# A change to a kernel

A Trainium2 kernel in raw Bass. Each change is traced through the code before it is run; then its result is given, and at the end why.

## The inputs

From the reference program:

~~~python
kernel_name = 'mk_conv_preact_d2_conv_nchw32_f63137'
_drawn_inputs = setup_inputs
def setup_inputs(seed: int = 0):
    np.random.seed(seed)
    _w = jnp.asarray
    def _rec_inputs():
        import jax
        import jax.numpy as jnp
        _gk = jax.random.key(seed)
        x = 7.22e-05 + 1 * jax.random.normal(jax.random.fold_in(_gk, 1), (4, 32, 256, 256), jnp.float32)
        return x
    x = _rec_inputs()
    def _L0_conv_setup():
        import jax, jax.numpy as jnp
        import numpy as np
        PI = np.pi
        EPS_A = 0.0001
        def _frft_1d(x, a):
            a = jnp.clip(a, EPS_A, 2.0 - EPS_A)
            N = x.shape[-1]
            x = jnp.fft.ifftshift(x, axes=-1)
            alpha = a * PI / 2.0
            tan_a2 = jnp.tan(a * PI / 4.0)
            sin_a = jnp.sin(alpha)
            n = jnp.arange(N, dtype=jnp.float32) - N // 2
            c1 = jnp.exp(-1j * PI * n ** 2 * tan_a2 / N)
            c2 = jnp.exp(-1j * PI * n ** 2 / (N * sin_a))
            y = jnp.fft.ifft(jnp.fft.fft(x * c1, axis=-1) * c2, axis=-1)
            y = y * c1 / jnp.sqrt(jnp.abs(sin_a) + 1e-12)
            return jnp.fft.fftshift(y, axes=-1)
        def _frft2d(x, ax, ay):
            y = _frft_1d(x, ay)
            y = jnp.swapaxes(_frft_1d(jnp.swapaxes(y, -1, -2), ax), -1, -2)
            return y
        key = jax.random.key(seed)
        kx, = jax.random.split(key, 1)
        B, C, H, W = (4, 32, 256, 256)
        x = jax.random.normal(kx, (B, C, H, W), dtype=jnp.float32)
        alpha = jnp.float32(0.5)
        w = jnp.zeros((C, 2 * C), dtype=jnp.float32)
        w = w.at[jnp.arange(C), jnp.arange(C)].set(1.0)
        return {'x': x, 'alpha': alpha, 'w': w}
    _L0_conv_all = _L0_conv_setup()
    _L0_conv_in = {k: v for k, v in _L0_conv_all.items() if k in ('alpha', 'w', )}
    del _L0_conv_all
    def _L1_conv_setup():
        import jax, jax.numpy as jnp
        import numpy as np
        key = jax.random.key(seed)
        k1, k2 = jax.random.split(key)
        x = jax.random.normal(k1, (8, 32, 252, 252), dtype=jnp.float32)
        weight = jax.random.normal(k2, (32, 32, 5, 5), dtype=jnp.float32)
        return {'x': x, 'weight': weight}
    _L1_conv_all = _L1_conv_setup()
    _L1_conv_in = {k: v for k, v in _L1_conv_all.items() if k in ('weight', )}
    del _L1_conv_all
    return {
        "x": x,
        "L0_conv_alpha": _L0_conv_in["alpha"],
        "L0_conv_w": _L0_conv_in["w"],
        "L1_conv_weight": _L1_conv_in["weight"],
    }
def setup_inputs(seed=0):
    import zlib
    import numpy as np
    out = dict(_drawn_inputs(seed))
    spreads = {}
    factors = {}
    for name, (base, spread) in spreads.items():
        noise = np.random.default_rng([zlib.crc32(name.encode()), seed]).standard_normal(out[name].shape)
        drawn = base * np.exp(spread * noise) if base else spread * noise
        out[name] = jnp.asarray(drawn.astype(out[name].dtype))
    for name, factor in factors.items():
        out[name] = (out[name] * factor).astype(out[name].dtype)
    return out
~~~

## The kernel

This version passes the check below. Parts that the changes do not touch are left out, as marked.

~~~python
from contextlib import ExitStack
import numpy as np
import concourse.bass as bass
from concourse import mybir
P = 128
F32 = mybir.dt.float32
F16 = mybir.dt.float16
I32 = mybir.dt.int32
ALU = mybir.AluOpType
ACT = mybir.ActivationFunctionType
AX_X = mybir.AxisListType.X
PI = float(np.float32(np.pi))
# ... lines 13 to 15 left out
TWO_PI_A = 6.28125
TWO_PI_B = float(np.float32(2 * np.pi - TWO_PI_A))
TWO_PI_C = float(np.float32(2 * np.pi - TWO_PI_A - np.float64(np.float32(2 * np.pi - TWO_PI_A))))
# ... lines 19 to 24 stand in the diff
    B, C, H, W = x.shape
    Q = P // C
# ... lines 27 to 64 stand in the diff
        quadm = sb("quadm", [P, P])
        ones = sb("ones", [P, P])
        tiny = sb("tiny", [P, 1])
# ... lines 68 to 70 left out
        res = sb("res", [P, 4, 2, W])
# ... lines 72 to 74 left out
        convw_raw = sq[:, :].rearrange("p a b c w -> p (a b c w)")[:, 0:3 * KT * P]\
# ... lines 76 to 82 left out
        outs = sb("outs", [P, 2, 2, W])
        ang_s = sb("ang_s", [P, 3, 3])
        sc = sb("sc", [P, 16])
        bst1 = sb("bst1", [P, C, 6])
        mv1 = sb("mv1", [P, NPAIR, 2])
        gn1 = sb("gn1", [P, 6, NPAIR])
        bst2 = sb("bst2", [P, NBLK, 6])
        gn2 = sb("gn2", [P, 16])
# ... lines 91 to 96 left out
        S = {n: ctx.enter_context(nc.semaphore(n)) for n in names}
        raw_in = [S["raw_in0"], S["raw_in1"]]
        res_in = [S[f"res_in{i}"] for i in range(4)]
        x1_out = [S[f"x1_out{i}"] for i in range(4)]
        st_in = [S["st_in0"], S["st_in1"]]
        first_in = [S["first_in0"], S["first_in1"]]
        cv_out = [S["cv_out0"], S["cv_out1"]]
        x_rows = x.rearrange("b c (k p) w -> b p c k w", p=P)
        x_stat = x.rearrange("b c (p r) w -> b p c (r w)", p=P)
# ... lines 106 to 114 stand in the diff
        class Pair:
            def __init__(self, p, j, c, k):
                self.p, self.j, self.c, self.k = p, j, c, k
        def walk(eng, step, n, start, ahead):
            for u, pair in ((0, Pair(0, 0, 0, 0)), (1, None), (2, Pair(1, 1, 0, 0))):
                start(u)
                step(u, u, pair)
            with eng.Fori(0, 3) as i:
                for q in range(4):
                    step(4 * i + (q + 3), (q + 3) % 4,
                         Pair(4 * i + (q + 2), q % 2, 2 * i + (1 + q // 2), (1 + q // 2) % 2))
            for u in range(15, n + 3):
                ahead(u - 15)
                step(u, u % 4, {HALF - 1: Pair(HALF - 2, 0, HALF // 2 - 1, 1), HALF + 1: Pair(HALF - 1, 1, HALF // 2 - 1, 1)}.get(u))
# ... lines 129 to 143 stand in the diff
                return pair.c + (HALF // 2 * self.h + 1)
            def ended(self, u, pair):
                if not self.conv:
# ... lines 147 to 168 left out
        GCOL = ((0, 0, EW), (3 * EW, 1, OW))
        def gcol_part(j):
            base, first, n = GCOL[j]
            part = parts[:, j, :].rearrange("p (i n) -> p i n", i=2)[:, :, first:first + n]
# ... lines 173 to 178 left out
        block = ctx.enter_context(nc.Block())
        @block.sync
        def _(sp):
# ... lines 182 to 194 left out
            def load_raw(hf, g, k, free=False):
                if not free:
                    wait(sp, "raw_n", hf.pairs + g - 1)
                sp.dma_start(raw[:, k, :, :, :], x_rows[bass.ds(hf.b, 1), :, bass.ds(2 * g, 2), :, :]
                             .rearrange("b p c k w -> (b p) c k w")).then_inc(raw_in[k], 16)
            sp.wait_ge(S["primed"], 1)
            for g in range(C // 4):
                if g >= 2:
                    wait(sp, "st1_done", 4 * (g - 1))
                sp.dma_start(four_channels(g % 2), x_stat[0, :, 4 * g:4 * g + 4, :]).then_inc(first_in[g % 2], 16)
# ... lines 205 to 245 stand in the diff
                load_raw(hf, 0, 0, free=True)
            def ahead(hf, k):
                if hf and k in (1, 2):
                    load_raw(hf, k + 1, k - 1)
            def half(hf):
# ... lines 251 to 255 left out
                        load_raw(hf, 2 * i + (k + 4), k)
                if hf.h == 0 and hf.conv:
                    start_conv(b - 1)
# ... lines 259 to 265 stand in the diff
                    if e is not None:
                        load_chunk(b - 1, e)
                    if hf.stat(u) is not None:
                        load_stats(b + 1, u - 3)
# ... lines 270 to 279 stand in the diff
                            store_out(b - 1, c, k)
                    if isinstance(u, int) and u == 2 and after(hf):
                        pre(after(hf))
                walk(sp, step, hf.n, lambda k: None, lambda k: ahead(after(hf), k))
            def last():
# ... lines 285 to 287 left out
                with sp.Fori(0, HALF // 2 - 1) as i:
                    for e, buf in enumerate((x1t, x1t_more)):
                        load_chunk(B - 1, 2 * i + (e + 2), buf, 2)
                        for k in range(2):
                            store_out(B - 1, 2 * i + e, k)
                for e in (HALF - 2, HALF - 1):
# ... lines 294 to 300 stand in the diff
            batches(sp, half, last)
        @block.gpsimd
        def _(pool):
# ... lines 304 to 307 left out
            nc.gpsimd.memset(Gmid[:, :], 0.0).then_inc(S["setup_p"], 1)
            pool.wait_ge(S["gcol_hi"], 1)
            for j in range(2):
                part, hi, lo = gcol_part(j)
                ins = nc.gpsimd.tensor_tensor(lo, part, hi, ALU.subtract)
            ins.then_inc(S["gcol_lo"], 1)
# ... lines 314 to 332 left out
            def half(hf):
# ... lines 334 to 341 left out
                def step(u, s, pair):
                    if hf.has(u):
                        n = hf.blocks(u)
                        pool.wait_ge(S["sq_done"], hf.first + u + 1)
                        nc.gpsimd.tensor_tensor(sq[:, s % 2, 0, 0:n], sq[:, s % 2, 0, 0:n], sq[:, s % 2, 1, 0:n], ALU.add)\
                            .then_inc(S["sum_done"], 1)
                    if hf.has(u - 1):
                        v, t, m = u - 1, (s + 3) % 4, hf.blocks(u - 1)
                        pool.wait_ge(S["rec_done"], hf.first + v + 1)
                        nc.gpsimd.tensor_tensor(ang[:, t, 0:m], trf[:, t, 0:m, 0, :], sq[:, t % 2, 0, 0:m], ALU.mult)\
                            .then_inc(S["u_done"], 1)
                    if hf.has(u):
                        pool.wait_ge(S["r_done"], hf.first + u + 1)
                        nc.gpsimd.tensor_tensor(sq[:, s % 2, 0, 0:n], sq[:, s % 2, 1, 0:n], mag[:, s, 0:n], ALU.add)\
                            .then_inc(S["d_done"], 1)
                    e = hf.next_chunk(pair, 0)
                    if e is not None:
                        chunk_differences(hf.b - 1, e)
                    e = hf.next_chunk(pair, 1)
                    if e is not None:
                        chunk_lo(hf.b - 1, e, 1 - pair.k)
# ... lines 363 to 377 left out
        def _(act):
            A = nc.scalar
# ... lines 380 to 384 left out
            for j in range(2):
                part, hi, lo = gcol_part(j)
                ins = A.copy(hi, part)
            ins.then_inc(S["gcol_hi"], 1)
            act.wait_ge(S["gcol_lo"], 1)
            for j in range(2):
                _, hi, lo = gcol_part(j)
                for im, to in zip((hi[:, 1, :], lo[:, 1, :]), minus_im(j)):
                    ins = A.activation(to, im, ACT.Copy, scale=-1.0)
# ... lines 394 to 397 left out
            def root_of_variance2(cb):
                act.wait_ge(S["gn2_v"], cb * 4 + 3)
                A.activation(gn2[:, 5:6], gn2[:, 4:5], ACT.Sqrt).then_inc(S["gn2_a"], 1)
            def pair_hi(hf, g, k):
                wait(act, "raw_n", hf.pairs + g + 1)
                A.copy(split[:, k, 0], fold[:, k % 2]).then_inc(S["raw_hi"], 1)
            def normalise(hf, g, k):
                act.wait_ge(S["link1"], (hf.b + 1) * LINKS1)
                act.wait_ge(raw_in[k], (hf.pairs + g) * 8 + (16 - 8 * k))
                A.activation(raw[:, k, 1], raw[:, k, 1], ACT.Identity, bias=gn1[:, 5, bass.ds(g, 1)],
                             scale=gn1[:, 4, bass.ds(g, 1)]).then_inc(S["norm_done"], 1)
            def chunk_hi(cb, e, k, buf=x1t):
                act.wait_ge(S["xc_dif"], cb * HALF + e + 1)
# ... lines 411 to 417 stand in the diff
                if hf and k == 0:
                    normalise(hf, 0, 0)
                    normalise(hf, 1, 1)
                    pair_hi(hf, 0, 0)
                if hf and k == 1:
                    pair_hi(hf, 1, 1)
                if hf and k == 2:
                    normalise(hf, 2, 0)
# ... lines 426 to 433 stand in the diff
                    pair_hi(hf, g + AHEAD, (k + AHEAD) % 4)
                    if not isinstance(g, int) or g + AHEAD + 1 < NPAIR:
                        normalise(hf, g + (AHEAD + 1), (k + AHEAD + 1) % 2)
# ... lines 437 to 466 left out
                def step(u, s, pair):
                    c = hf.ended(u, pair)
                    if c is not None:
                        rows_out(hf.b - 1, c, 1)
                    if hf.has(u):
                        n = hf.blocks(u)
                        act.wait_ge(S["s2_mm"], hf.first + u + 1)
                        k = 2 * (s % 2)
                        A.copy(odd[:, s % 2, 0:n, :], psum[:, k:k + n, 2 * EW:512])
                        A.copy(trf[:, s, 0:n, :, 0:EW:EW - 1], psum[:, k:k + n, 0:2 * EW]
                               .rearrange("p j (i w) -> p j i w", i=2)[:, :, :, 0:EW:EW - 1]).then_inc(S["odd_done"], 1)
                    angle(u, s)
                    e = hf.next_chunk(pair, 1)
                    if e is not None:
                        chunk_hi(hf.b - 1, e, 1 - pair.k)
                    roots(u, s)
                    if pair is not None and hf.conv and pair.j:
                        rows_out(hf.b - 1, pair.c + HALF // 2 * hf.h, 0)
                def start(k):
                    if k == 2 and hf.h == 1 and hf.stats:
                        root_of_variance1(hf.b + 1)
# ... lines 488 to 504 left out
        def _(dve):
            V = nc.vector
            chain = [0]
            def link(ins):
                chain[0] += 1
                ins.then_inc(S["link"], 1)
                dve.wait_ge(S["link"], chain[0])
# ... lines 512 to 539 left out
            link(V.reciprocal(sc[:, 4:5], acc[:, 2:3]))
            link(V.tensor_tensor(sc[:, 5:6], acc[:, 1:2], sc[:, 4:5], ALU.mult))
            link(V.tensor_scalar(sc[:, 6:7], acc[:, 0:1], float(W), None, ALU.mult))
# ... lines 543 to 549 stand in the diff
            link(V.tensor_scalar(th[:, 0:2], th[:, 0:2], sc[:, 5:6], 1.0 / W, ALU.mult, ALU.mult))
            link(V.tensor_scalar(th[:, 4:260], th[:, 4:260], sc[:, 5:6], 1.0 / W, ALU.mult, ALU.mult))
            link(V.tensor_scalar(th[:, 2:4], th[:, 2:4], sc[:, 7:8], None, ALU.mult))
# ... lines 553 to 560 left out
            V.tensor_scalar(kk, kk, -1.0, HALF_PI, ALU.mult, ALU.add).then_inc(S["setup_v"], 1)
# ... lines 562 to 564 left out
            for t in range(2):
                for k in range(2):
                    V.tensor_scalar(kern[:, t, k, 0:256], dft[:, t, k, :], cos_[:, 2 + k:3 + k], None, ALU.mult)
                    ins = V.tensor_scalar(kern[:, t, k, 256:512], dft[:, t, k, :], sc[:, 10 + k:11 + k], None, ALU.mult)
# ... lines 569 to 580 left out
            for j, (t0, t1, ur, ui, gr, gi) in enumerate(work):
                V.tensor_scalar(t0, psum[:, j, 0:256], sc[:, 12 + j // 2:13 + j // 2], None, ALU.mult)
                ins = V.tensor_scalar(t1, psum[:, j, 0:256], sc[:, 14 + j // 2:15 + j // 2], None, ALU.mult)
            link(ins)
            for j, (t0, t1, ur, ui, gr, gi) in enumerate(work):
                V.scalar_tensor_tensor(ur, psum[:, j, 256:512], sc[:, 14 + j // 2:15 + j // 2], t0, ALU.mult, ALU.add)
                ins = V.scalar_tensor_tensor(ui, psum[:, j, 256:512], sc[:, 12 + j // 2:13 + j // 2], t1,
                                             ALU.mult, ALU.subtract)
            link(ins)
            for t0, t1, ur, ui, gr, gi in work:
# ... lines 591 to 593 left out
                ins = V.tensor_tensor(t0, ur, rs, ALU.mult)
            link(ins)
            for t0, t1, ur, ui, gr, gi in work:
                V.tensor_tensor(gr, gr, t1, ALU.add)
                ins = V.tensor_tensor(gi, gi, t0, ALU.subtract)
            ins.then_inc(S["parts_done"], 1)
            dve.wait_ge(S["parts_done"], 1)
# ... lines 601 to 616 stand in the diff
                    dve.wait_ge(st_in[k], (b - 1) * (16 * NPAIR) + 16 * p + 16)
                    V.bn_stats(bst1[:, bass.ds(2 * p + k, 1), :].rearrange("p c s -> p (c s)"), stat_in[:, k, :])\
                        .then_inc(S["st1_done"], 1)
            def link1(ins, b, n):
                ins.then_inc(S["link1"], 1)
                dve.wait_ge(S["link1"], b * LINKS1 + n)
            mean, var, w0, w1 = (gn1[:, n, :] for n in range(4))
            def spread1(b):
                dve.wait_ge(S["st1_done"], (b + 1) * C + PRIME["st1_done"])
                V.memset(gn1[:, 2:4, :], 0.0)
                for g in range(NPAIR):
                    ins = V.bn_aggr(mv1[:, g, :], bst1[:, 2 * g:2 * g + 2, :].rearrange("p c s -> p (c s)"))
                ins.then_inc(S["st1_v"], 1)
            def mean1(b):
# ... lines 631 to 633 left out
                V.tensor_tensor(w0, w0, w0, ALU.mult).then_inc(S["st1_v"], 1)
            def scale1(b):
# ... lines 636 to 641 left out
                link1(V.reciprocal(w0, w1), b, 3)
                link1(V.tensor_tensor(w0, w0, var, ALU.mult), b, 4)
# ... lines 644 to 650 stand in the diff
            mean1(0)
            scale1(0)
            def link2(ins, b, n):
                ins.then_inc(S["link2"], 1)
                dve.wait_ge(S["link2"], b * LINKS2 + n)
            def fold_pair(hf, g, k):
                dve.wait_ge(S["link1"], (hf.b + 1) * LINKS1)
                dve.wait_ge(raw_in[k], (hf.pairs + g) * 8 + (16 - 8 * k))
                V.tensor_scalar(raw[:, k, 0], raw[:, k, 0], gn1[:, 4, bass.ds(g, 1)], gn1[:, 5, bass.ds(g, 1)],
                                ALU.mult, ALU.add).then_inc(S["norm_own"], 1)
                wait(dve, "raw_lo", hf.pairs + g - 1)
# ... lines 662 to 668 left out
                V.tensor_copy(e[:, :, :, 0].rearrange("p f n -> p n f"), a[:, :, 0:P + 1:P]).then_inc(S["raw_n"], 1)
# ... lines 670 to 672 left out
            def normalise_x1(cb, e, buf=x1t, loads=None):
                dve.wait_ge(S["xc_in" if buf is x1t else "xc_more_in"], (cb * HALF + e + 1 if loads is None else loads) * 16)
                V.tensor_scalar(buf[:, 0:CB, 1:1 + W], buf[:, 0:CB, 1:1 + W], gn2[:, 11:12], gn2[:, 12:13],
                                ALU.mult, ALU.add).then_inc(S["xc_pad"], 1)
                dve.wait_ge(S["xc_pad"], cb * HALF + e + 1)
# ... lines 678 to 681 left out
            def add_middle(cb, c):
                dve.wait_ge(S["cv_mm"], cb * (3 * HALF) + 3 * c + 2)
                for k in range(2):
                    wait(dve, "cv_part", cb * NOUT + 2 * c + (k + 1))
                    V.scalar_tensor_tensor(outs[:, k], psum[:, 6, :].rearrange("p (j w) -> p j w", j=2), gn2[:, 9:10],
# ... lines 687 to 699 stand in the diff
                dve.wait_ge(S["gn2_v"], b * 4 + 2)
                V.scalar_tensor_tensor(gn2[:, 4:5], sums2[:, 2:3], EPS, gn2[:, 3:4], ALU.add, ALU.add)\
                    .then_inc(S["gn2_v"], 1)
# ... lines 703 to 727 stand in the diff
                V.tensor_scalar(convw[:, 0], convw_raw[:, :, :, :], gn2[:, 14:15], None, ALU.mult)\
                    .then_inc(S["w_ready"], 1)
                wait(dve, "w_ready", b * 2 + 1)
                V.scalar_tensor_tensor(convw[:, 1], convw_raw[:, :, :, :], gn2[:, 14:15], convw[:, 0],
                                       ALU.mult, ALU.subtract).then_inc(S["w_ready"], 1)
            def half(hf):
# ... lines 734 to 743 stand in the diff
                        product_lo(2 * g + e, (2 * k + e) % 4)
                parts = {1: mean2, 3: var2, 4: scale2, 5: factor2} if hf.h == 0 and hf.conv else {}
# ... lines 746 to 760 left out
                def step(u, s, pair):
                    c = hf.ended(u, pair)
                    if c is not None:
                        add_middle(b - 1, c)
                    if hf.has(u):
                        n, k = hf.blocks(u), 2 * (s % 2)
                        dve.wait_ge(S["odd_done"], hf.first + u + 1)
                        ev = psum[:, k:k + n, 0:2 * EW].rearrange("p j (i w) -> p j i w", i=2)[:, :, :, 1:EW - 1]
                        od = odd[:, s % 2, 0:n, :].rearrange("p j (i w) -> p j i w", i=2)
                        V.tensor_tensor(trf[:, s, 0:n, :, 1:EW - 1], ev, od, ALU.add)
                        V.tensor_tensor(trf[:, s, 0:n, :, W - 1:EW - 1:-1], ev, od, ALU.subtract).then_inc(S["y_free"], 1)
                    if hf.has(u - 1):
                        v, t, m = u - 1, (s + 3) % 4, hf.blocks(u - 1)
                        d = sq[:, t % 2, 0, 0:m]
                        dve.wait_ge(S["d_done"], hf.first + v + 1)
                        V.reciprocal(d, d).then_inc(S["rec_done"], 1)
                    if hf.has(u - 2):
                        v, t, m = u - 2, (s + 2) % 4, hf.blocks(u - 2)
                        dve.wait_ge(S["sgn_done"], hf.first + v + 1)
                        V.scalar_tensor_tensor(ang[:, t, 0:m], ang[:, t, 0:m], float(np.pi / 4), trf[:, t, 0:m, 1, :],
# ... lines 781 to 792 stand in the diff
                        for e in range(m):
                            V.bn_stats(bst2[:, bass.ds(2 * v + (e + 2 * HALF * hf.h), 1), :].rearrange("p c s -> p (c s)"),
                                       res[:, t, e, :]).then_inc(S["st2_done"], 1)
                    if hf.stat(u) is not None:
                        pair_stats(b + 1, u - 3)
                    e = hf.next_chunk(pair, 0)
                    if e is not None:
                        normalise_x1(b - 1, e)
                def start(k):
                    if hf.h == 1 and hf.stats:
                        (spread1, mean1, scale1)[k](b + 1)
# ... lines 804 to 820 left out
        def _(pe):
            T = nc.tensor
            pe.wait_ge(S["g_ready"], 1)
            for j, r, tables in ((0, 0, (0,)), (1, 0, (1,)), (2, 1, (0, 1))):
                terms = [(t, k) for t in tables for k in range(2)]
                for t, k in terms:
                    ins = T.matmul(psum[:, j, :], dft[:, t, k, P * r:P * r + P], kern[:, t, k, :],
                                   start=(t, k) == terms[0], stop=(t, k) == terms[-1])
            ins.then_inc(S["setup_mm"], 1)
            def sum1(b, n):
# ... lines 831 to 834 left out
                else:
                    T.matmul(sums1_sq, ones[:, :], gn1[:, 2, :], start=True, stop=True).then_inc(S["st1_p"], 1)
            def sum2(cb, n):
                pe.wait_ge(S["gn2_v"], cb * 4 + (1, 2, 4)[n])
                to, by, of = ((sums2[:, 0:2], quadm, gn2[:, 0:2]), (sums2[:, 2:3], quadm, gn2[:, 7:8]),
# ... lines 840 to 846 stand in the diff
                wait(pe, "xc_lo", cb * HALF + chunk + 1)
                passes = [(kx, xt, wt) for kx in range(KT) for xt, wt in ((0, 0), (1, 0), (0, 1))]
                cut = len(passes) // 2
                for n, mine in ((0, passes), (1, passes[:cut])) if j == 0 else ((1, passes[cut:]), (2, passes)):
                    if n == 0:
                        wait(pe, "cv_part", cb * NOUT + 2 * chunk - 1)
                    if n == 1 and j == 0:
                        wait(pe, "cv_free", cb * NOUT + 2 * chunk)
                    if n == 2:
                        wait(pe, "cv_part", cb * NOUT + 2 * chunk)
                    blocks = (slice(0, 6, 5), slice(1, 4, 2), slice(2, 5, 2))[n]
                    for kx, xt, wt in mine:
                        ins = T.matmul(psum[:, 5 + n, :], convw[:, wt, (0, 2, 1)[n], kx, :],
                                       conv_in[:, k, xt, blocks, 4 - kx:4 - kx + W],
                                       start=(kx, xt, wt) == passes[0], stop=(kx, xt, wt) == passes[-1])
# ... lines 862 to 869 stand in the diff
                    first = not isinstance(hf.first, int) or hf.first > 0
                    if first and s == 0:
                        wait(pe, "y_free", hf.first)
                    if first and s == 2:
                        pe.wait_ge(S["x1_done"], hf.first)
                    if s >= 2 and hf.conv:
                        wait(pe, "cv_free", (b - 1) * NOUT + HALF * hf.h)
                    if sums is not None:
                        sum2(b - 1, sums)
                    for f in range(2):
# ... lines 880 to 882 left out
                        for kb in range(NB):
                            for xt, gt in ((0, 0), (0, 1), (1, 0)):
                                ins = T.matmul(psum[:, 2 * s + f, :].rearrange("p (i r) -> p i r", i=2)[:, :, 0:R],
# ... lines 886 to 928 left out
                def step(u, s, pair):
                    if isinstance(u, int) and u == 0:
                        wait(pe, "s1_free", hf.chans + C)
                    def part():
                        if pair is not None and hf.conv:
                            conv_part(b - 1, pair.c + HALF // 2 * hf.h, pair.k, pair.j)
                    early = isinstance(u, int) and u in (0, HALF + 1)
                    if early:
                        part()
                    if hf.has(u):
                        transform(u, s, hf.blocks(u))
                    if hf.has(u - 3):
                        mix(u - 3, (s + 1) % 4, hf.blocks(u - 3))
                    if not early:
                        part()
                def start(k):
                    if k and hf.h == 1 and hf.stats:
                        sum1(b + 1, k - 1)
# ... lines 947 to 958 left out
def kernel(**inputs):
# ... lines 960 to 963 left out
    B, C, H, W = x.shape
    Q = P // C
    w0 = np.asarray(inputs["L0_conv_w"])
    w1 = np.asarray(inputs["L1_conv_weight"])
    KT = w1.shape[-1]
# ... lines 969 to 985 stand in the diff
    frq = (n - W // 2).astype(np.float64) ** 2
    grid_sq = np.concatenate([pos.reshape(2, P).T, frq.reshape(2, P).T, np.tile(pos, (P, 1))], axis=1).astype(np.float32)
# ... lines 988 to 996 left out
    args.append(nc.dram_tensor("x1_dram", (B, P, H // Q + 1, W), f32, kind="Internal").ap())
# ... lines 998 to 1000 left out
~~~

## The check

Each version is built for the chip and then run in the instruction-level simulator with its race detector on. The run must end, and the outputs must be finite and agree with the reference within bounds. A version can fail by a data race, a semaphore race, a deadlock, NaN or inf, wrong values, a read of memory that it has not written, or a refusal by the build. The simulator fills memory that was never written with NaN and refuses most reads of bytes that still belong to an earlier tile.

## Change 1, to the kernel above

~~~diff
--- before.py
+++ after.py
@@ -19,6 +19,7 @@
 ROUND = 12582912.0
 X_SCALE = 64.0
 G_SCALE = 4096.0
+ROW_SCALE = 64.0
 W_SCALE = 128.0
 EPS = 1e-5
 def frft_conv_kernel(nc, x, alpha, grid_sq, dft_cos, dft_sin, mix_w, conv_w, tap, quad_mean, out, x1_dram):
@@ -27,38 +28,38 @@
     NPAIR = C // 2
     NB = H // P
     EW, OW = W // 2 + 1, W // 2 - 1
-    NBLK = H // Q + 1
-    NUNIT = NBLK // 2 + 1
+    NBLK = H // Q
+    NUNIT = NBLK // 2
     HALF = NUNIT // 2
-    ROWS = (HALF * 2 * Q, HALF * 2 * Q + Q)
-    RMAX = ROWS[1]
-    EXT = H + 4
+    R = HALF * 2 * Q
     WP = W + 4
     KT = 5
     NOUT = H // Q // 2
     AHEAD = 3
     LINKS1 = 10
-    LINKS2 = 15
+    LINKS2 = 14
+    RES_IN = (19, 16, 16, 16)
+    X1_OUT = (14, 8, 8, 10)
     CB = 5
-    assert P == Q * C and NB == 2 and NBLK == 65 and NUNIT == 33 and NOUT == 2 * HALF
+    assert P == Q * C and NB == 2 and NBLK == 64 and NUNIT == 32 and NOUT == 2 * HALF
     with ExitStack() as ctx:
         def sb(name, shape, dt=F32):
             return ctx.enter_context(nc.sbuf_tensor(name, shape, dt))
         psum = ctx.enter_context(nc.psum_tensor("psum", [P, 8, 512], F32))
-        arena = sb("arena", [P, 8 * RMAX * C // 2])
+        arena = sb("arena", [P, 8 * R * C // 2])
         Zflat = arena[:, :].bitcast(F16).rearrange("p (l n) -> p l n", l=8)
-        Z = arena[:, :].bitcast(F16).rearrange("p (t k r c) -> p t k r c", t=2, k=4, c=C)
+        Z = arena[:, :].bitcast(F16).rearrange("p (t k j c q) -> p t k j c q", t=2, k=4, c=C, q=Q)
         dft = arena[:, 0:1024].rearrange("p (s k m) -> p s k m", s=2, k=2)
         kern = arena[:, 1024:3072].rearrange("p (s k n) -> p s k n", s=2, k=2)
         part_tmp = arena[:, 3072:6144].rearrange("p (i n) -> p i n", n=256)
         parts = arena[:, 6144:7680].rearrange("p (j n) -> p j n", j=3)
         g_sum = arena[:, 7680:8192]
         grid = arena[:, 8192:8712].rearrange("p (i n) -> p i n", i=2)
-        Zmid = sb("Zmid", [P, RMAX * C], F16)
-        Grow = sb("Grow", [P, 2, NB, 2, EXT], F16)
+        Zmid = sb("Zmid", [P, R * C], F16)
+        Grow = sb("Grow", [P, 2, NB, 2, H], F16)
         Gcol = sb("Gcol", [P, 2, 3 * (EW + OW)], F16)
         Gmid = sb("Gmid", [P, 2 * EW], F16)
-        neg_mid = sb("neg_mid", [1, 2, EW], F16)
+        mid = sb("mid", [1, 2, 3, EW], F16)
         mixw = sb("mixw", [P, 2, P])
         convw = sb("convw", [P, 2, 3, KT, P], F16)
         tapm = sb("tapm", [P, 2, P])
@@ -106,9 +107,12 @@
         sums1 = psum[:, 4, 192:192 + 2 * NPAIR]
         sums1_sq = psum[:, 4, 224:224 + NPAIR]
         sums2 = psum[:, 5, 240:244]
-        def rows_of(s, n):
-            return psum[:, 2 * s:2 * s + 2, :].rearrange("p j (i r) -> p (j i) r", i=2)[:, :, 0:n]
-        PRIME = {"raw_n": 2, "raw_lo": 2, "s1_free": 4, "y_free": 2, "cv_free": 2, "cv_part": 2, "cv_out0": 64, "cv_out1": 64,
+        def rows_of(s):
+            return psum[:, 2 * s:2 * s + 2, :].rearrange("p f (i r) -> p (f i) r", i=2)[:, :, 0:R]\
+                .rearrange("p k (j q) -> p k j q", q=Q)
+        def z_rows(t, c):
+            return Z[:, t, :, :, bass.ds(c, 1), :].rearrange("p k j c q -> p k j (c q)")
+        PRIME = {"raw_n": 2, "raw_lo": 2, "s1_free": 4, "y_free": 2, "cv_free": 2, "cv_part": 2, "cv_out0": 32, "cv_out1": 32,
                  "st1_done": 2, "xc_lo": 1, "w_ready": 1, "x1_out0": 16, "x1_out1": 16, "x1_out2": 16, "x1_out3": 16}
         def wait(eng, name, n):
             eng.wait_ge(S[name], n + PRIME.get(name, 0))
@@ -129,15 +133,14 @@
         class Half:
             def __init__(self, b, h, conv, stats):
                 self.b, self.h, self.conv, self.stats = b, h, conv, stats
-                self.n = HALF + h
+                self.n = HALF
                 self.first = b * NUNIT + HALF * h
                 self.pairs = (b * 2 + h) * NPAIR
                 self.chans = (b * 2 + h) * C
-                self.rows = ROWS[h]
             def has(self, v):
                 return not isinstance(v, int) or 0 <= v < self.n
             def blocks(self, v):
-                return 1 if isinstance(v, int) and v == HALF else 2
+                return 2
             def next_chunk(self, pair, j):
                 if pair is None or not self.conv or pair.j != j or (self.h and isinstance(pair.c, int) and pair.c == HALF // 2 - 1):
                     return None
@@ -205,41 +208,63 @@
             sp.wait_ge(S["g_ready"], 2)
             sp.wait_ge(S["setup_p"], 1)
             for r, (t, im) in enumerate(((0, 0), (0, 0), (1, 0), (0, 1), (0, 1), (1, 1))):
-                first = neg_mid[0:1, t, :] if im else Grow[0:1, t, 1, 0, 1:1 + EW]
-                second = Grow[0:1, t, 1, 0 if im else 1, 1:1 + EW]
-                sp.dma_start(Gmid[r:r + 1, 0:EW], first).then_inc(S["mid_in"], 16)
-                sp.dma_start(Gmid[r:r + 1, EW:2 * EW], second).then_inc(S["mid_in"], 16)
+                sp.dma_start(Gmid[r:r + 1, 0:EW], mid[0:1, t, 2 * im, :]).then_inc(S["mid_in"], 16)
+                sp.dma_start(Gmid[r:r + 1, EW:2 * EW], mid[0:1, t, 1 - im, :]).then_inc(S["mid_in"], 16)
+            def is_first(hf, u):
+                return hf.h == 0 and isinstance(u, int) and u == 0
             def load_res(hf, u, s):
                 b, h = hf.b, hf.h
-                per = 9 if s == 0 else 8
-                wait(sp, f"x1_out{s}", b * (16 * per) + 64 * h + 4 * (u - s))
-                for q in range(Q):
-                    row = 8 * u + (q - 1 + 8 * HALF * h)
-                    if isinstance(u, int) and u == 0 and h == 0 and q == 0:
-                        rows = x[bass.ds(b, 1), :, 1:4:2, :]
-                    elif isinstance(u, int) and u == HALF:
-                        r = [H - 1, H - 2, H - 3, 2][q]
-                        rows = x[bass.ds(b, 1), :, r:r + 1, :]
-                    else:
-                        rows = x[bass.ds(b, 1), :, bass.ds(row, 2, step=4), :]
-                    sp.dma_start(res[C * q:C * q + C, s, 0:hf.blocks(u), :], rows.rearrange("b c r w -> (b c) r w"))\
-                      .then_inc(res_in[s], 16)
+                past = 64 * h + 4 * (u - s)
+                if not is_first(hf, u):
+                    past = past + 16 * (X1_OUT[s] - 8) * (s == 0)
+                wait(sp, f"x1_out{s}", b * (16 * X1_OUT[s]) + past)
+                if is_first(hf, u):
+                    for q in range(Q):
+                        n = (q - 1) % H
+                        sp.dma_start(res[q::Q, s, 0, :], x[bass.ds(b, 1), :, n:n + 1, :].rearrange("b c r w -> (b c) (r w)"))\
+                            .then_inc(res_in[s], 16)
+                    sp.dma_start(res[:, s, 1, :], x[bass.ds(b, 1), :, Q - 1:2 * Q - 1, :].rearrange("b c q w -> (b c) q w"))\
+                        .then_inc(res_in[s], 16)
+                else:
+                    for j in range(2):
+                        sp.dma_start(res[:, s, j, :], x[bass.ds(b, 1), :, bass.ds(8 * u + (8 * HALF * h + Q * j - 1), Q), :]
+                                     .rearrange("b c q w -> (b c) q w")).then_inc(res_in[s], 16)
+            def store_x1(hf, v, t):
+                b = hf.b
+                sp.wait_ge(S["x1_done"], hf.first + v + 1)
+                if not is_first(hf, v):
+                    sp.dma_start(x1_dram[bass.ds(b, 1), :, bass.ds(2 * v + 2 * HALF * hf.h, 2), :]
+                                 .rearrange("b p j w -> (b p) j w"), res[:, t, :, :]).then_inc(x1_out[t], 16)
+                else:
+                    sp.dma_start(x1_dram[bass.ds(b, 1), :, 1:2, :].rearrange("b p j w -> (b p) j w"), res[:, t, 1:2, :])\
+                        .then_inc(x1_out[t], 16)
+                def row(block, q, j, of):
+                    sp.dma_start(x1_dram[bass.ds(b, 1), q::Q, block:block + 1, :].rearrange("b c j w -> (b c) (j w)"),
+                                 res[of::Q, t, j, :]).then_inc(x1_out[t], 16)
+                if is_first(hf, v):
+                    for q in range(1, Q):
+                        row(0, q, 0, q)
+                    row(0, 0, 0, 2)
+                    row(NBLK, 0, 0, 0)
+                    row(NBLK, 3, 0, 3)
+                if hf.h == 1 and isinstance(v, int) and v == HALF - 1:
+                    row(NBLK, 1, 1, 3)
+                    row(NBLK, 2, 1, 2)
             def load_chunk(cb, e, buf=x1t, ring=1):
                 wait(sp, "xc_lo", cb * HALF + e + (1 - ring))
                 sp.dma_start(buf[:, 0:CB, 1:1 + W], x1_dram[bass.ds(cb, 1), :, bass.ds(4 * e, CB), :]
                              .rearrange("b p j w -> (b p) j w")).then_inc(S["xc_in" if buf is x1t else "xc_more_in"], 16)
             def store_out(cb, c, k):
                 wait(sp, "cv_free", cb * NOUT + 2 * c + (k + 1))
-                for q in range(Q):
-                    sp.dma_start(out[bass.ds(cb, 1), :, bass.ds(16 * c + (4 * k + q), 2, step=8), :]
-                                 .rearrange("b c r w -> (b c) r w"), outs[C * q:C * q + C, k, :, :])\
-                      .then_inc(cv_out[k], 16)
+                for j in range(2):
+                    sp.dma_start(out[bass.ds(cb, 1), :, bass.ds(16 * c + (8 * j + 4 * k), Q), :]
+                                 .rearrange("b c q w -> (b c) q w"), outs[:, k, j, :]).then_inc(cv_out[k], 16)
             def load_weights(cb):
                 sp.wait_ge(S["u_done"], (cb + 1) * NUNIT)
                 sp.dma_start(convw_raw[:, 0:2], conv_w).then_inc(S["w_in"], 16)
             def start_conv(cb):
                 for s in range(4):
-                    wait(sp, f"x1_out{s}", (cb + 1) * (16 * (9 if s == 0 else 8)))
+                    wait(sp, f"x1_out{s}", (cb + 1) * (16 * X1_OUT[s]))
                 load_chunk(cb, 0)
             def pre(hf):
                 load_raw(hf, 1, 1)
@@ -259,7 +284,7 @@
                 load_res(hf, 0, 0)
                 sp.wait_ge(S["s1_free"], hf.chans + C + 4)
                 for r, (t, ri) in enumerate(((0, 0), (1, 0), (0, 0), (0, 1), (1, 1), (0, 1))):
-                    sp.dma_start(Zmid[r:r + 1, 0:hf.rows * C], Zflat[0:1, 4 * t + 2 + ri, 0:hf.rows * C])\
+                    sp.dma_start(Zmid[r:r + 1, :], Zflat[0:1, 4 * t + 2 + ri, :])\
                       .then_inc(S["zmid_in"], 16)
                 def step(u, s, pair):
                     e = hf.next_chunk(pair, 0)
@@ -270,10 +295,7 @@
                     if hf.has(u - 1) and not (isinstance(u, int) and u == 1):
                         load_res(hf, u - 1, (s + 3) % 4)
                     if hf.has(u - 3):
-                        v, t, m = u - 3, (s + 1) % 4, hf.blocks(u - 3)
-                        sp.wait_ge(S["x1_done"], hf.first + v + 1)
-                        sp.dma_start(x1_dram[bass.ds(b, 1), :, bass.ds(2 * v + 2 * HALF * hf.h, m), :]
-                                     .rearrange("b p j w -> (b p) j w"), res[:, t, 0:m, :]).then_inc(x1_out[t], 16)
+                        store_x1(hf, u - 3, (s + 1) % 4)
                     c = hf.ended(u, pair)
                     if c is not None:
                         for k in range(2):
@@ -294,7 +316,7 @@
                     for k in range(2):
                         store_out(B - 1, e, k)
                 for k in range(2):
-                    wait(sp, f"cv_out{k}", B * HALF * 64)
+                    wait(sp, f"cv_out{k}", B * HALF * 32)
             pre(Half(0, 0, False, True))
             for k in range(4):
                 ahead(Half(0, 0, False, True), k)
@@ -411,7 +433,7 @@
                 A.copy(conv_in[:, k, 0], buf[:, :, :]).then_inc(S["xc_hi"], 1)
             def rows_out(cb, c, k):
                 act.wait_ge(S["cv_mm"], cb * (3 * HALF) + 3 * c + (2 * k + 1))
-                wait(act, f"cv_out{k}", cb * (HALF * 64) + c * 64)
+                wait(act, f"cv_out{k}", cb * (HALF * 32) + c * 32)
                 A.activation(outs[:, k, :, :], psum[:, 5 + 2 * k, :].rearrange("p (j w) -> p j w", j=2),
                              ACT.Identity, bias=gn2[:, 8:9], scale=gn2[:, 9:10]).then_inc(S["cv_part"], 1)
             def ahead(hf, k):
@@ -426,8 +448,7 @@
             def half(hf):
                 def product_hi(c, s):
                     act.wait_ge(S["s1_mm"], hf.chans + c + 1)
-                    A.activation(Z[:, 0, :, 0:hf.rows, bass.ds(c, 1)].rearrange("p k r c -> p k (r c)"),
-                                 rows_of(s, hf.rows), ACT.Copy, scale=1.0 / G_SCALE).then_inc(S["z_hi"], 1)
+                    A.activation(z_rows(0, c), rows_of(s), ACT.Copy).then_inc(S["z_hi"], 1)
                 def pair(g, k):
                     for e in range(2):
                         product_hi(2 * g + e, (2 * k + e) % 4)
@@ -543,7 +564,7 @@
             link(V.reciprocal(sc[:, 7:8], sc[:, 6:7]))
             link(V.tensor_scalar(sc[:, 8:9], acc[:, 0:1], 1e-12, None, ALU.add))
             link(V.reciprocal(sc[:, 9:10], sc[:, 8:9]))
-            link(V.tensor_scalar(mixw[:, 0, :], mixw[:, 0, :], sc[:, 9:10], 1.0 / (X_SCALE * G_SCALE), ALU.mult, ALU.mult))
+            link(V.tensor_scalar(mixw[:, 0, :], mixw[:, 0, :], sc[:, 9:10], 1.0 / (ROW_SCALE * G_SCALE), ALU.mult, ALU.mult))
             link(V.tensor_scalar(mixw[:, 1, :], mixw[:, 1, :], -2.0 / float(np.pi), None, ALU.mult))
             th, kk = grid[:, 0, :], grid[:, 1, :]
             link(V.tensor_scalar(th, th, PI, None, ALU.mult))
@@ -601,16 +622,17 @@
             link(V.tensor_tensor(g_sum, parts[:, 0, :], parts[:, 1, :], ALU.add))
             rows = [full.rearrange("p (i n) -> p i n", i=2) for full in (g_sum, parts[:, 2, :])]
             for j in range(2):
-                ins = V.tensor_copy(Grow[:, 0, j, :, 1:1 + H], rows[j])
+                V.tensor_scalar(Grow[:, 0, j, :, 1:H], rows[j][:, :, 0:H - 1], ROW_SCALE / G_SCALE, None, ALU.mult)
+                V.tensor_scalar(Grow[:, 0, j, :, 0:1], rows[j][:, :, H - 1:H], ROW_SCALE / G_SCALE, None, ALU.mult)
+            link(V.tensor_copy(mid[0:1, 0, 0:2, :], rows[1][0:1, :, 0:EW]))
+            V.tensor_tensor(mid[0:1, 1, 0:2, :], rows[1][0:1, :, 0:EW], mid[0:1, 0, 0:2, :], ALU.subtract)
+            for j in range(2):
+                V.scalar_tensor_tensor(Grow[:, 1, j, :, 1:H], rows[j][:, :, 0:H - 1], ROW_SCALE / G_SCALE,
+                                       Grow[:, 0, j, :, 1:H], ALU.mult, ALU.subtract)
+                ins = V.scalar_tensor_tensor(Grow[:, 1, j, :, 0:1], rows[j][:, :, H - 1:H], ROW_SCALE / G_SCALE,
+                                             Grow[:, 0, j, :, 0:1], ALU.mult, ALU.subtract)
             link(ins)
-            for j in range(2):
-                ins = V.tensor_tensor(Grow[:, 1, j, :, 1:1 + H], rows[j], Grow[:, 0, j, :, 1:1 + H], ALU.subtract)
-            link(ins)
-            for to, of in ((0, 2), (H + 1, H - 1), (H + 2, H - 2), (H + 3, 3)):
-                for t in range(2):
-                    V.tensor_copy(Grow[:, t, :, :, to:to + 1], Grow[:, t, :, :, of:of + 1])
-            V.tensor_scalar(neg_mid[0:1, :, :], Grow[0:1, :, 1, 1, 1:1 + EW], -1.0, None, ALU.mult)\
-                .then_inc(S["g_ready"], 1)
+            V.tensor_scalar(mid[0:1, :, 2, :], mid[0:1, :, 1, :], -1.0, None, ALU.mult).then_inc(S["g_ready"], 1)
             first_stats(range(3, C // 4))
             def pair_stats(b, p):
                 for k in range(2):
@@ -644,7 +666,7 @@
                 link1(V.tensor_tensor(w0, w0, w1, ALU.add), b, 5)
                 link1(V.tensor_scalar(w0, w0, 0.5, None, ALU.mult), b, 6)
                 link1(V.reciprocal(w0, w0), b, 7)
-                link1(V.tensor_scalar(gn1[:, 4, :], w0, X_SCALE, None, ALU.mult), b, 8)
+                link1(V.tensor_copy(gn1[:, 4, :], w0), b, 8)
                 link1(V.tensor_tensor(w0, mean, gn1[:, 4, :], ALU.mult), b, 9)
                 V.tensor_scalar(gn1[:, 5, :], w0, -1.0, None, ALU.mult).then_inc(S["link1"], 1)
             spread1(0)
@@ -687,13 +709,12 @@
                                            outs[:, k], ALU.mult, ALU.add).then_inc(S["cv_free"], 1)
             def spread2(b):
                 dve.wait_ge(S["st2_done"], (b + 1) * NBLK)
-                link2(V.tensor_copy(bst2[0:C, 0, :], bst2[0:C, NBLK - 1, :]), b, 1)
                 V.memset(gn2[:, 4:8], 0.0)
-                V.bn_aggr(gn2[:, 0:2], bst2[:, 0:NBLK - 1, :].rearrange("p j s -> p (j s)")).then_inc(S["gn2_v"], 1)
+                V.bn_aggr(gn2[:, 0:2], bst2[:, :, :].rearrange("p j s -> p (j s)")).then_inc(S["gn2_v"], 1)
             def mean2(b):
                 dve.wait_ge(S["gn2_p"], b * 3 + 1)
-                link2(V.tensor_copy(gn2[:, 2:4], sums2[:, 0:2]), b, 2)
-                link2(V.tensor_tensor(gn2[:, 6:7], gn2[:, 0:1], gn2[:, 2:3], ALU.subtract), b, 3)
+                link2(V.tensor_copy(gn2[:, 2:4], sums2[:, 0:2]), b, 1)
+                link2(V.tensor_tensor(gn2[:, 6:7], gn2[:, 0:1], gn2[:, 2:3], ALU.subtract), b, 2)
                 V.tensor_tensor(gn2[:, 7:8], gn2[:, 6:7], gn2[:, 6:7], ALU.mult).then_inc(S["gn2_v"], 1)
             def var2(b):
                 dve.wait_ge(S["gn2_p"], b * 3 + 2)
@@ -703,25 +724,25 @@
             def scale2(b):
                 dve.wait_ge(S["gn2_a"], b + 1)
                 dve.wait_ge(S["gn2_v"], b * 4 + 3)
-                link2(V.reciprocal(gn2[:, 6:7], gn2[:, 5:6]), b, 4)
-                link2(V.tensor_tensor(gn2[:, 6:7], gn2[:, 6:7], gn2[:, 4:5], ALU.mult), b, 5)
-                link2(V.tensor_tensor(gn2[:, 6:7], gn2[:, 6:7], gn2[:, 5:6], ALU.add), b, 6)
-                link2(V.tensor_scalar(gn2[:, 10:11], gn2[:, 6:7], 0.5, None, ALU.mult), b, 7)
+                link2(V.reciprocal(gn2[:, 6:7], gn2[:, 5:6]), b, 3)
+                link2(V.tensor_tensor(gn2[:, 6:7], gn2[:, 6:7], gn2[:, 4:5], ALU.mult), b, 4)
+                link2(V.tensor_tensor(gn2[:, 6:7], gn2[:, 6:7], gn2[:, 5:6], ALU.add), b, 5)
+                link2(V.tensor_scalar(gn2[:, 10:11], gn2[:, 6:7], 0.5, None, ALU.mult), b, 6)
                 V.tensor_tensor(wmax[:, 1:2], wmax[:, 0:1], gn2[:, 10:11], ALU.add).then_inc(S["gn2_v"], 1)
-                link2(V.reciprocal(gn2[:, 7:8], gn2[:, 10:11]), b, 8)
-                link2(V.tensor_scalar(gn2[:, 11:12], gn2[:, 7:8], X_SCALE, None, ALU.mult), b, 9)
-                link2(V.scalar_tensor_tensor(gn2[:, 12:13], gn2[:, 2:3], -1.0, gn2[:, 11:12], ALU.mult, ALU.mult), b, 10)
+                link2(V.reciprocal(gn2[:, 7:8], gn2[:, 10:11]), b, 7)
+                link2(V.tensor_scalar(gn2[:, 11:12], gn2[:, 7:8], X_SCALE, None, ALU.mult), b, 8)
+                link2(V.scalar_tensor_tensor(gn2[:, 12:13], gn2[:, 2:3], -1.0, gn2[:, 11:12], ALU.mult, ALU.mult), b, 9)
                 dve.wait_ge(S["w_in"], (b + 2) * 16)
                 V.scalar_tensor_tensor(convw_raw[:, 0:2, 3, :], tapm[:, :, :], gn2[:, 10:11], convw_raw[:, 0:2, 3, :],
                                        ALU.mult, ALU.add).then_inc(S["link2"], 1)
             def factor2(b):
                 dve.wait_ge(S["gn2_p"], b * 3 + 3)
                 link2(V.tensor_scalar(gn2[:, 13:14].bitcast(I32), sums2[:, 3:4].bitcast(I32), 0x7F800000, None,
-                                      ALU.bitwise_and), b, 12)
+                                      ALU.bitwise_and), b, 11)
                 V.tensor_copy(gn2[:, 8:9], gn2[:, 2:3])
                 V.tensor_scalar(gn2[:, 9:10], gn2[:, 13:14], 1.0 / (W_SCALE * X_SCALE), None, ALU.mult)
-                link2(V.reciprocal(gn2[:, 14:15], gn2[:, 13:14]), b, 13)
-                link2(V.tensor_tensor(convw_raw[:, 2], convw_raw[:, 0], convw_raw[:, 1], ALU.add), b, 14)
+                link2(V.reciprocal(gn2[:, 14:15], gn2[:, 13:14]), b, 12)
+                link2(V.tensor_tensor(convw_raw[:, 2], convw_raw[:, 0], convw_raw[:, 1], ALU.add), b, 13)
                 V.tensor_scalar(gn2[:, 14:15], gn2[:, 14:15], W_SCALE, None, ALU.mult).then_inc(S["link2"], 1)
             def weights(b):
                 dve.wait_ge(S["link2"], (b + 1) * LINKS2)
@@ -734,10 +755,7 @@
                 b = hf.b
                 def product_lo(c, s):
                     dve.wait_ge(S["z_hi"], hf.chans + c + 1)
-                    V.scalar_tensor_tensor(Z[:, 1, :, 0:hf.rows, bass.ds(c, 1)].rearrange("p k r c -> p k (r c)"),
-                                           rows_of(s, hf.rows), 1.0 / G_SCALE,
-                                           Z[:, 0, :, 0:hf.rows, bass.ds(c, 1)].rearrange("p k r c -> p k (r c)"),
-                                           ALU.mult, ALU.subtract).then_inc(S["s1_free"], 1)
+                    V.tensor_tensor(z_rows(1, c), rows_of(s), z_rows(0, c), ALU.subtract).then_inc(S["s1_free"], 1)
                 def pair(g, k):
                     fold_pair(hf, g + AHEAD, (k + AHEAD) % 2)
                     for e in range(2):
@@ -781,12 +799,12 @@
                                                ALU.subtract, ALU.mult).then_inc(S["ang_done"], 1)
                     if hf.has(u - 3):
                         v, t, m = u - 3, (s + 1) % 4, hf.blocks(u - 3)
-                        per = 9 if t == 0 else 8
                         dve.wait_ge(S["mix_mm"], hf.first + v + 1)
+                        more = 128 * hf.h + 16 * (RES_IN[t] - 16)
                         if isinstance(v, int):
-                            dve.wait_ge(res_in[t], b * (64 * per) + 256 * hf.h + 64 * (v // 4 + 1))
+                            dve.wait_ge(res_in[t], b * (16 * RES_IN[t]) + 32 * (v // 4 + 1) + more)
                         else:
-                            dve.wait_ge(res_in[t], b * (64 * per) + 256 * hf.h + 16 * v + (64 - 16 * t))
+                            dve.wait_ge(res_in[t], b * (16 * RES_IN[t]) + 8 * v + (32 - 8 * t + more))
                         V.tensor_tensor(res[:, t, 0:m, :], psum[:, 4, 0:256 * m].rearrange("p (j w) -> p j w", j=m),
                                         res[:, t, 0:m, :], ALU.add).then_inc(S["x1_done"], 1)
                         dve.wait_ge(S["x1_done"], hf.first + v + 1)
@@ -840,7 +858,7 @@
                               (sums2[:, 3:4], ones, wmax[:, 1:2]))[n]
                 T.matmul(to, by[:, :], of, start=True, stop=True).then_inc(S["gn2_p"], 1)
             def sum2_read(cb, n):
-                name, value = (("link2", cb * LINKS2 + 2), ("gn2_v", cb * 4 + 3), ("link2", cb * LINKS2 + 12))[n]
+                name, value = (("link2", cb * LINKS2 + 1), ("gn2_v", cb * 4 + 3), ("link2", cb * LINKS2 + 11))[n]
                 pe.wait_ge(S[name], value)
             def conv_part(cb, chunk, k, j):
                 wait(pe, "w_ready", cb * 2 + 2)
@@ -862,8 +880,7 @@
                     if n != 1 or j == 1:
                         ins.then_inc(S["cv_mm"], 1)
             def half(hf):
-                b, R = hf.b, hf.rows
-                first_row = ROWS[0] * hf.h
+                b, first_row = hf.b, R * hf.h
                 def channel(c, k, e, sums=None):
                     s = (2 * k + e) % 4
                     wait(pe, "s1_free", hf.chans + c - 3)
@@ -969,17 +986,17 @@
     mix_w = np.zeros((P, 2, P), w0.dtype)
     for q in range(Q):
         for part in range(2):
-            mix_w[q * C:(q + 1) * C, part, q * C:(q + 1) * C] = w0[:, part * C:(part + 1) * C].T
+            mix_w[q::Q, part, q::Q] = w0[:, part * C:(part + 1) * C].T
     conv_w = np.zeros((P, 2, KT, P), w1.dtype)
     tap = np.zeros((P, 2, P), np.float32)
     for q in range(Q):
         for ky in range(KT):
             kb, qi = divmod(q + 4 - ky, Q)
             for kx in range(KT):
-                conv_w[qi * C:(qi + 1) * C, kb, kx, q * C:(q + 1) * C] = w1[:, :, ky, kx].T
+                conv_w[qi::Q, kb, kx, q::Q] = w1[:, :, ky, kx].T
         kb, qi = divmod(q + 1, Q)
-        tap[qi * C:(qi + 1) * C, kb, q * C:(q + 1) * C] = np.eye(C, dtype=np.float32)
-    group = (np.arange(P) % C) // 2
+        tap[qi::Q, kb, q::Q] = np.eye(C, dtype=np.float32)
+    group = np.arange(P) // (2 * Q)
     quad_mean = ((group[:, None] == group[None, :]) / (2.0 * Q)).astype(np.float32)
     n = np.arange(W)
     pos = np.minimum(n, W - n).astype(np.float64) ** 2
~~~

### Trace

**Step 1. Hunks in order.**
- Constants: `ROW_SCALE`; `NBLK` 65→64, `NUNIT` 33→32, `R = 128`, `LINKS2` 15→14, `RES_IN`, `X1_OUT`.
- Buffers: `Z` becomes (t k j c q), `Zmid` and `Grow` shrink, `mid` replaces `neg_mid`.
- `rows_of`, `z_rows`; primes of `cv_out0/1` 64→32.
- `Half`: always 16 units of two blocks.
- SP: `Gmid` fills from `mid`; `is_first`, `load_res`, `store_x1`, `store_out`, `start_conv`; counts on `res_in`, `x1_out`, `cv_out`.
- ACT: `cv_out` waits; `product_hi` unscaled.
- DVE: scale of `mixw`; `Grow` and `mid` built; `gn1[:, 4]` unscaled; `link2` renumbered; `product_lo`; `res_in` waits.
- PE: `link2` values and R.
- Host: partition order c*4+q in weights, tap and group.

**Step 2. Space and layout of `Z`.** The arena is 8·128·16 = 16384 fp32, or 32768 fp16, which equals 2·4·32·32·4. The `grid` view ends at 8712, inside it. `z_rows` and `rows_of` both give [P, 4, 32, 4]. The 128 columns of one block stay contiguous in the flat view (c, q inside j), so block addressing in `transform` can hold; its lines are left out. Space shrinks everywhere except `mid` (2·3·129 fp16, 1548 bytes), which replaces a 516-byte tile.

**Step 3. Scales.** Before, the row product was 64x · 4096g / 4096 = 64xg. Now x is unscaled and `Grow` holds `rows * ROW_SCALE / G_SCALE` = 64g, so `Z` is again 64xg, and `mixw` divides by 64·4096. `mid` copies `rows[1]` without the factor, so `Gmid` keeps the column scale of 4096. These agree.

**Step 4. `Grow` and `mid` ordering.** Is anything read before it is complete? `mid` hi is under `link`, then its lo is subtracted. The hi writes of `Grow` precede that linked copy on the same queue. The Trainium skill states that a DVE read after write needs a semaphore or one intervening DVE op, and both stand here: the linked copy, and the `mid` subtract. The negation of `mid[0:1, :, 1, :]` follows `link(ins)` placed after the four later ops. `g_ready` is raised last. For `Gmid`, im=0 takes (re, im) and im=1 takes (-im, re), as before.

**Step 5. `link2` numbering.** The copy that was number 1 is removed. Counting now: mean2 1, 2; scale2 3 to 9, then an increment as 10; factor2 11, 12, 13, then 14. `LINKS2 = 14`, and PE waits for 1 and 11. Consistent. The removed copy put row 255's statistics into block 0, q=0; the new load puts row 255 there directly, since (0-1) % 256 = 255. The 64 blocks therefore cover each row once, and `(b + 1) * NBLK` matches two `bn_stats` per unit.

**Step 6. Partition order on the host.** `mix_w[q::Q, part, q::Q]`, `conv_w[qi::Q, ..., q::Q]` and `tap` use p = 4c+q. The group is p // 8, a pair of channels. `outs[:, k, j, :]` goes to rows 16c+8j+4k+q, the rows of the old form. Two DMAs make 32 per store, matching the `c * 32` waits.

**Step 7. `res_in` counts.** The first unit of a batch issues 4+1 = 5 DMAs on slot 0, other units two. Slot 0 per batch: 5 + 7·2 = 19. DVE for v=0 in the loop waits 8·0 + 32 + 16·3 = 80 = 5·16. For v=4 it waits 32+32+48 = 112 = 7·16. In the second half `128 * hf.h` adds four units of 32. These counts close for both halves.

**Step 8. `x1_out` counts as intended.** If `store_x1` takes its first branch, it issues one store of block 1, three for q=1..3, one `row(0, 0, 0, 2)`, and two rows of block 64: seven DMAs. Slot 0 then has 7+7 = 14. Slot 3 has 8 plus two extra rows at v=15, h=1, which is 10. `X1_OUT = (14, 8, 8, 10)` agrees with the intention. `load_res` adds 16·(14-8) = 96 on slot 0 after the first unit.

**Step 9. Is that branch reached?** `is_first` requires `isinstance(u, int) and u == 0`. For `load_res`, `load_res(hf, 0, 0)` is called with a Python 0 before the walk, so the load takes the branch. For the store, the call is `store_x1(hf, u - 3, (s + 1) % 4)` inside `step`. `walk` is not in the diff:
- Python ints are u = 0, 1, 2 only, then `range(15, n + 3)`, that is 15 to 18.
- In between, `with eng.Fori(0, 3) as i` calls `step(4 * i + (q + 3), ...)`, u = 3 to 14.

With u = 0, 1, 2, `hf.has(u - 3)` sees the ints -3, -2, -1 and is false. The store of v=0 occurs at u=3, with i=0, q=0, where v is the expression `4 * i`, a loop register value rather than an int. `is_first` is therefore False when the code is built, for every store in every batch.

Could that expression be an int? `has` tests `not isinstance(v, int)`, and the DVE step keeps a separate `else` branch with `8 * v + (32 - 8 * t + more)` for exactly these trips. One loop body serves i = 0, 1, 2, so it could not contain the special case for i=0 alone.

**Step 10. Follow it.** For b=0, h=0, the semaphore of slot 0 starts at its prime of 16. At u=3 SP stores v=0 through the ordinary branch: one DMA, +16, total 32.
- u=3 loads unit 2 into slot 2, u=4 loads unit 3 into slot 3; both need 0 beyond the prime.
- u=5 (i=0, q=2): `load_res(hf, 4, 0)`. `is_first` is False, so past = 4·(4-0) + 16·6 = 112. With the prime the wait is for 128.

The value is 32, and the next store on slot 0 is v=4, at u=7, later in the same SP program. SP stops at u=5. Only the DMAs issued by `store_x1` raise `x1_out0` beyond its prime.

**Step 11. What the others do.** DVE needs `res_in[0]` at 112 for v=4, which that blocked load should raise, so DVE stops there; PE and ACT follow through `x1_done` and `y_free`. Nothing breaks the cycle.

**Step 12. Remaining places.** The last special store, v=15 at u=18, is an int and is reached. The DMAs with `res[q::Q]` step partitions in dim 0, which the Trainium skill's warning on later dims does not touch. `load_res` pairs a [128, 256] SBUF side with a [32, 4, 256] DRAM side; the printed lines do not show whether a shape check objects. Without the special store, block 64's rows q=0 and q=3 would also stay unwritten and block 0 q=0 would hold row 255, but the hang is met before any convolution chunk is loaded.

**Step 13. Forecast.** The certain fault is the unreachable first-unit branch in `store_x1`: SP waits for 128 on `x1_out0`, which can reach only 32. The missing reflected rows would be a later fault. A build refusal over DMA shapes is the lesser possibility. The run is expected to hang in the first half of batch 0.

Verdict before the run: it deadlocks (chance of passing: 4 in 100).

### Result

The version deadlocked.

~~~text
DeadlockException: Deadlock detected!
simulate(): machine quiescent with 11 timeline(s) still parked — deadlock:
  Core 0: SP waits for an instruction of its own.
  The program has branches, so an instruction said to be still to come may never run.
  Core 0: SP is stuck at I-18053 (FusedRegOps, just before kernel.py:230): x1_out0 (Sem145) is 32 and must be >= 128. SP I-204 (DMACopy, kernel.py:236) adds 16 on each pass of its loop, and SP is stuck in that loop at I-18053; 11 more instructions would add to it.
  Core 0: DVE is stuck at I-7462 (RegisterAlu, just before kernel.py:640): st_in0 (Sem149) is 48 and must be >= 64. SP I-164 (DMACopy, kernel.py:196) adds 16 on each pass of its loop, and SP is stuck in that loop at I-18053; 15 more instructions would add to it.
  Core 0: ACT is stuck at I-4082 (Activation, kernel.py:483): y_free (Sem127) is 9 and must be >= 10. DVE I-7277 (TensorTensor, kernel.py:789) adds 1 on each pass of its loop
~~~

## Trying a fix

Steps 9 and 10 found it. The message's `x1_out0` at 32 against 128 is SP's wait for unit 4. A repair must make every slot-0 store cost 16 and take the edge rows at an unrolled step, where unit 0's slot is already reused, so from `x1_dram`.

~~~diff
--- before.py
+++ after.py
@@ -40,5 +40,5 @@
     LINKS2 = 14
     RES_IN = (19, 16, 16, 16)
-    X1_OUT = (14, 8, 8, 10)
+    X1_OUT = (8, 8, 8, 13)
     CB = 5
     assert P == Q * C and NB == 2 and NBLK == 64 and NUNIT == 32 and NOUT == 2 * HALF
@@ -216,6 +216,4 @@
                 b, h = hf.b, hf.h
                 past = 64 * h + 4 * (u - s)
-                if not is_first(hf, u):
-                    past = past + 16 * (X1_OUT[s] - 8) * (s == 0)
                 wait(sp, f"x1_out{s}", b * (16 * X1_OUT[s]) + past)
                 if is_first(hf, u):
@@ -233,22 +231,17 @@
                 b = hf.b
                 sp.wait_ge(S["x1_done"], hf.first + v + 1)
-                if not is_first(hf, v):
-                    sp.dma_start(x1_dram[bass.ds(b, 1), :, bass.ds(2 * v + 2 * HALF * hf.h, 2), :]
-                                 .rearrange("b p j w -> (b p) j w"), res[:, t, :, :]).then_inc(x1_out[t], 16)
-                else:
-                    sp.dma_start(x1_dram[bass.ds(b, 1), :, 1:2, :].rearrange("b p j w -> (b p) j w"), res[:, t, 1:2, :])\
-                        .then_inc(x1_out[t], 16)
-                def row(block, q, j, of):
-                    sp.dma_start(x1_dram[bass.ds(b, 1), q::Q, block:block + 1, :].rearrange("b c j w -> (b c) (j w)"),
-                                 res[of::Q, t, j, :]).then_inc(x1_out[t], 16)
-                if is_first(hf, v):
-                    for q in range(1, Q):
-                        row(0, q, 0, q)
-                    row(0, 0, 0, 2)
-                    row(NBLK, 0, 0, 0)
-                    row(NBLK, 3, 0, 3)
+                sp.dma_start(x1_dram[bass.ds(b, 1), :, bass.ds(2 * v + 2 * HALF * hf.h, 2), :]
+                             .rearrange("b p j w -> (b p) j w"), res[:, t, :, :]).then_inc(x1_out[t], 16)
+                def stored(block, q):
+                    return x1_dram[bass.ds(b, 1), q::Q, block:block + 1, :].rearrange("b c j w -> (b c) (j w)")
+                def row(block, q, of):
+                    sp.dma_start(stored(block, q), of).then_inc(x1_out[t], 16)
                 if hf.h == 1 and isinstance(v, int) and v == HALF - 1:
-                    row(NBLK, 1, 1, 3)
-                    row(NBLK, 2, 1, 2)
+                    row(NBLK, 1, res[3::Q, t, 1, :])
+                    row(NBLK, 2, res[2::Q, t, 1, :])
+                    row(NBLK, 0, stored(0, 0))
+                    row(NBLK, 3, stored(0, 3))
+                    wait(sp, f"x1_out{t}", b * (16 * X1_OUT[t]) + 16 * (X1_OUT[t] - 1))
+                    row(0, 0, stored(0, 2))
             def load_chunk(cb, e, buf=x1t, ring=1):
                 wait(sp, "xc_lo", cb * HALF + e + (1 - ring))
~~~

Slot 0 now gains 16 per unit, so unit 4 waits for 32. Slot 3 gains eight unit stores and five edge rows, 13 in all. The wait at twelve puts the read of row 255 before its overwrite, and unit 0's store was waited for long before. `start_conv` waits for all 13. New risks are the DRAM to DRAM copies over interleaved rows and value errors that the hang hid; together they leave a fair chance of failing. Chance of passing: 77 in 100.

The patched version passed the check.

The run confirms the new counts and values in the simulator; the patched version was not run on a chip. The patch cures the fault, giving up unit 0's edge stores straight from `res` and adding one wait of SP per batch; rows q=1 and q=2 of block 64 still come straight from `res`. "A repair must make every slot-0 store cost 16" is too strong: making u = 3 a Python int would also keep the count of 14. No run tested the wait at twelve alone.

## Why change 1 failed

The decisive rule comes from the code. `isinstance(u, int)` is tested while the program is built, so a special case is emitted only where the index passed to it is a Python int. A total that assumes the case has to match what is emitted.

Before the change the same `walk` was harmless: unit 0's store had no special form, and the special load got a literal 0.

A chip would hang as well, since SP waits on a count that only its own later code raises; the Trainium skill lists unsatisfiable waits as a cause of hangs.

The trace in hindsight. Steps 9 and 10 decided it.

One step is false. Step 11 says "DVE needs `res_in[0]` at 112 for v=4 ... so DVE stops there". The message shows DVE waiting for `st_in0`, 48 against 64. That is p = 3, so u = 6, one step before v = 4 is due. SP stopped at u = 5, where `load_stats(b + 1, u - 3)` had served p = 2.

The passing run settles step 12's doubt over DMA shapes. The patched version also lacks the second fault, the unwritten rows of block 64 and row 255 left in block 0: it copies those rows inside `x1_dram` at the end of each batch. That fault's values were not run. Step 2 left the block addressing in `transform` to omitted lines; the outputs of the patched version agree with the reference.

To carry over. When a change adds a build-time special case for one unit, find the trip in which each consumer handles that unit and check that its index is a Python int there; then recount the semaphore totals that assume the case is taken.
